# Gather-index preparation in the edge aggregation moved from GpSimd to VectorE, with the semaphores between Pool and VectorE rearranged

A Trainium2 kernel in raw Bass, reviewed for correctness before it was run.

## The reference

~~~python
import numpy as np
import jax
import jax.numpy as jnp
def _softmax(x, axis=-1):
    return jax.nn.softmax(x, axis=axis)
def _gelu(x):
    return jax.nn.gelu(x, approximate=True)
def _silu(x):
    return jax.nn.silu(x)
def _sigmoid(x):
    return jax.nn.sigmoid(x)
def _layernorm(x, axis=-1, eps=1e-05):
    m = jnp.mean(x, axis=axis, keepdims=True)
    v = jnp.var(x, axis=axis, keepdims=True)
    return (x - m) / jnp.sqrt(v + eps)
def _scatter_add(tgt, idx, src, axis=0):
    return tgt.at[idx].add(src)
def _segment_sum(src, seg, n):
    return jax.ops.segment_sum(src, seg, n)
kernel_name = 'mk_gps_d1_gnn_r8_a391cb'
def setup_inputs(seed: int=0):
    np.random.seed(seed)
    _w = jnp.asarray
    def _rec_inputs():
        import jax
        import jax.numpy as jnp
        _gk = jax.random.key(seed)
        x = -5.39e-05 + 0.9998 * jax.random.normal(jax.random.fold_in(_gk, 1), (12500, 256), jnp.float32)
        _s = jax.random.randint(jax.random.fold_in(_gk, 2), (100000,), 0, 12500, jnp.int32)
        _d = jax.random.randint(jax.random.fold_in(_gk, 3), (100000,), 0, 12500, jnp.int32)
        _loop = jnp.arange(12500, dtype=jnp.int32)
        src = jnp.concatenate([_s, _d, _loop])
        dst = jnp.concatenate([_d, _s, _loop])
        _o = jnp.argsort(dst, stable=True)
        src = src[_o]
        dst = dst[_o]
        return (x, src, dst)
    x, src, dst = _rec_inputs()
    def _L0_gnn_setup():
        import jax, jax.numpy as jnp
        import numpy as np
        NUM_NODES = 12500
        IN_CH = 256
        HIDDEN = 128
        OUT_CH = 256
        NUM_EDGES = 400000
        def gcn_conv(x, W, b, src, dst, num_nodes):
            h = x @ W
            loop = jnp.arange(num_nodes, dtype=src.dtype)
            s = jnp.concatenate([src, loop])
            d = jnp.concatenate([dst, loop])
            deg = jax.ops.segment_sum(jnp.ones_like(d, dtype=h.dtype), d, num_segments=num_nodes)
            dinv = jnp.where(deg > 0, jax.lax.rsqrt(deg), 0.0)
            norm = dinv[s] * dinv[d]
            msg = h[s] * norm[:, None]
            out = jax.ops.segment_sum(msg, d, num_segments=num_nodes)
            return out + b
        key = jax.random.key(seed)
        k1, k2, k3, k4 = jax.random.split(key, 4)
        edge_index = jax.random.randint(k1, (2, NUM_EDGES), 0, NUM_NODES, dtype=jnp.int64)
        node_features = jax.random.normal(k2, (NUM_NODES, IN_CH), dtype=jnp.float32)
        W1 = jax.random.normal(k3, (IN_CH, HIDDEN), dtype=jnp.float32) * (1.0 / np.sqrt(IN_CH))
        b1 = jnp.zeros((HIDDEN,), dtype=jnp.float32)
        W2 = jax.random.normal(k4, (HIDDEN, OUT_CH), dtype=jnp.float32) * (1.0 / np.sqrt(HIDDEN))
        b2 = jnp.zeros((OUT_CH,), dtype=jnp.float32)
        return {'node_features': node_features, 'W1': W1, 'b1': b1, 'W2': W2, 'b2': b2, 'edge_index': edge_index}
    _L0_gnn_all = _L0_gnn_setup()
    _L0_gnn_in = {k: v for k, v in _L0_gnn_all.items() if k in ('W1', 'b1', 'W2', 'b2')}
    del _L0_gnn_all
    def _L0_mix_setup():
        import jax, jax.numpy as jnp
        import numpy as np
        N, F, C, H = (32, 512, 256, 8)
        D = C // H
        EPS_ATTN = 1e-06
        EPS_LN = 1e-05
        def layer_norm(x, g, b):
            mu = jnp.mean(x, axis=-1, keepdims=True)
            var = jnp.var(x, axis=-1, keepdims=True)
            return (x - mu) * jax.lax.rsqrt(var + EPS_LN) * g + b
        key = jax.random.key(seed)
        ks = jax.random.split(key, 8)
        s = 1.0 / np.sqrt(C)
        return {'x': jax.random.normal(ks[0], (N, F, C), jnp.float32), 'Wqkv': jax.random.uniform(ks[1], (3 * C, C), jnp.float32, -s, s), 'ln1_g': jnp.ones((C,), jnp.float32), 'ln1_b': jnp.zeros((C,), jnp.float32), 'W1': jax.random.uniform(ks[2], (C, C), jnp.float32, -s, s), 'b1': jax.random.uniform(ks[3], (C,), jnp.float32, -s, s), 'W2': jax.random.uniform(ks[4], (C, C), jnp.float32, -s, s), 'b2': jax.random.uniform(ks[5], (C,), jnp.float32, -s, s), 'ln2_g': jnp.ones((C,), jnp.float32), 'ln2_b': jnp.zeros((C,), jnp.float32)}
    _L0_mix_all = _L0_mix_setup()
    _L0_mix_in = {k: v for k, v in _L0_mix_all.items() if k in ('Wqkv', 'ln1_g', 'ln1_b', 'W1', 'b1', 'W2', 'b2', 'ln2_g', 'ln2_b')}
    del _L0_mix_all
    def _L0_ffn_setup():
        import jax, jax.numpy as jnp
        import numpy as np
        B, S, D, E, H, K = (4, 512, 256, 8, 512, 2)
        key = jax.random.key(seed)
        ks = jax.random.split(key, 6)
        x = jax.random.normal(ks[0], (B, S, D), jnp.float32)
        Wg = jax.random.normal(ks[1], (D, E), jnp.float32) * 0.02
        bg = jnp.zeros((E,), jnp.float32)
        W1 = jax.random.normal(ks[2], (E, D, H), jnp.float32) * 0.02
        b1 = jnp.zeros((E, H), jnp.float32)
        W2 = jax.random.normal(ks[3], (E, H, D), jnp.float32) * 0.02
        b2 = jnp.zeros((E, D), jnp.float32)
        return {'x': x, 'Wg': Wg, 'bg': bg, 'W1': W1, 'b1': b1, 'W2': W2, 'b2': b2}
    _L0_ffn_all = _L0_ffn_setup()
    _L0_ffn_in = {k: v for k, v in _L0_ffn_all.items() if k in ('Wg', 'bg', 'W1', 'b1', 'W2', 'b2')}
    del _L0_ffn_all
    return {'x': x, 'src': src, 'dst': dst, 'L0_gnn_W1': _L0_gnn_in['W1'], 'L0_gnn_b1': _L0_gnn_in['b1'], 'L0_gnn_W2': _L0_gnn_in['W2'], 'L0_gnn_b2': _L0_gnn_in['b2'], 'L0_mix_Wqkv': _L0_mix_in['Wqkv'], 'L0_mix_ln1_g': _L0_mix_in['ln1_g'], 'L0_mix_ln1_b': _L0_mix_in['ln1_b'], 'L0_mix_W1': _L0_mix_in['W1'], 'L0_mix_b1': _L0_mix_in['b1'], 'L0_mix_W2': _L0_mix_in['W2'], 'L0_mix_b2': _L0_mix_in['b2'], 'L0_mix_ln2_g': _L0_mix_in['ln2_g'], 'L0_mix_ln2_b': _L0_mix_in['ln2_b'], 'L0_ffn_Wg': _L0_ffn_in['Wg'], 'L0_ffn_bg': _L0_ffn_in['bg'], 'L0_ffn_W1': _L0_ffn_in['W1'], 'L0_ffn_b1': _L0_ffn_in['b1'], 'L0_ffn_W2': _L0_ffn_in['W2'], 'L0_ffn_b2': _L0_ffn_in['b2']}
def reference(x, src, dst, L0_gnn_W1, L0_gnn_b1, L0_gnn_W2, L0_gnn_b2, L0_mix_Wqkv, L0_mix_ln1_g, L0_mix_ln1_b, L0_mix_W1, L0_mix_b1, L0_mix_W2, L0_mix_b2, L0_mix_ln2_g, L0_mix_ln2_b, L0_ffn_Wg, L0_ffn_bg, L0_ffn_W1, L0_ffn_b1, L0_ffn_W2, L0_ffn_b2):
    import jax
    import jax.numpy as jnp
    def _L0_gnn_ref(node_features, W1, b1, W2, b2, edge_index):
        import jax, jax.numpy as jnp
        import numpy as np
        NUM_NODES = 12500
        IN_CH = 256
        HIDDEN = 128
        OUT_CH = 256
        NUM_EDGES = 400000
        def gcn_conv(x, W, b, src, dst, num_nodes):
            h = x @ W
            loop = jnp.arange(num_nodes, dtype=src.dtype)
            s = jnp.concatenate([src, loop])
            d = jnp.concatenate([dst, loop])
            deg = jax.ops.segment_sum(jnp.ones_like(d, dtype=h.dtype), d, num_segments=num_nodes)
            dinv = jnp.where(deg > 0, jax.lax.rsqrt(deg), 0.0)
            norm = dinv[s] * dinv[d]
            msg = h[s] * norm[:, None]
            out = jax.ops.segment_sum(msg, d, num_segments=num_nodes)
            return out + b
        src, dst = (edge_index[0], edge_index[1])
        x = gcn_conv(node_features, W1, b1, src, dst, NUM_NODES)
        x = jax.nn.relu(x)
        x = gcn_conv(x, W2, b2, src, dst, NUM_NODES)
        return x
    def _L0_mix_ref(x, Wqkv, ln1_g, ln1_b, W1, b1, W2, b2, ln2_g, ln2_b):
        import jax, jax.numpy as jnp
        import numpy as np
        N, F, C, H = (32, 512, 256, 8)
        D = C // H
        EPS_ATTN = 1e-06
        EPS_LN = 1e-05
        def layer_norm(x, g, b):
            mu = jnp.mean(x, axis=-1, keepdims=True)
            var = jnp.var(x, axis=-1, keepdims=True)
            return (x - mu) * jax.lax.rsqrt(var + EPS_LN) * g + b
        n, f, c = x.shape
        qkv = jnp.einsum('nfc,oc->nfo', x, Wqkv)
        q, k, v = jnp.split(qkv, 3, axis=-1)
        q = q.reshape(n, f, H, D)
        k = k.reshape(n, f, H, D)
        v = v.reshape(n, f, H, D)
        q = jax.nn.elu(q) + 1.0
        k = jax.nn.elu(k) + 1.0
        kv = jnp.einsum('nshd,nshm->nhmd', k, v)
        ksum = jnp.sum(k, axis=1)
        z = 1.0 / (jnp.einsum('nlhd,nhd->nlh', q, ksum) + EPS_ATTN)
        t = jnp.einsum('nlhd,nhmd,nlh->nlhm', q, kv, z)
        t = t.reshape(n, f, c)
        x1 = layer_norm(t + x, ln1_g, ln1_b)
        h = jax.nn.gelu(jnp.einsum('nfc,oc->nfo', x1, W1) + b1, approximate=False)
        y = jnp.einsum('nfc,oc->nfo', h, W2) + b2
        return layer_norm(y + x1, ln2_g, ln2_b)
    def _L0_ffn_ref(x, Wg, bg, W1, b1, W2, b2):
        import jax, jax.numpy as jnp
        import numpy as np
        B, S, D, E, H, K = (4, 512, 256, 8, 512, 2)
        Bv, Sv, Dv = x.shape
        gate_scores = x @ Wg + bg
        _, idx = jax.lax.top_k(gate_scores, K)
        mask = jax.nn.one_hot(idx, E, dtype=x.dtype).sum(axis=-2)
        xf = x.reshape(-1, Dv)
        mf = mask.reshape(-1, E)
        h = jax.nn.gelu(jnp.einsum('td,edh->teh', xf, W1) + b1[None], approximate=False)
        y = jnp.einsum('teh,ehd->ted', h, W2) + b2[None]
        out = jnp.einsum('ted,te->td', y, mf)
        return out.reshape(Bv, Sv, Dv)
    edge_index = jnp.stack([src, dst])
    xn = _layernorm(x, axis=-1)
    x = x + _L0_gnn_ref(xn, L0_gnn_W1, L0_gnn_b1, L0_gnn_W2, L0_gnn_b2, edge_index) + _L0_mix_ref(xn[None], L0_mix_Wqkv, L0_mix_ln1_g, L0_mix_ln1_b, L0_mix_W1, L0_mix_b1, L0_mix_W2, L0_mix_b2, L0_mix_ln2_g, L0_mix_ln2_b)[0]
    x = x + _L0_ffn_ref(_layernorm(x, axis=-1)[None], L0_ffn_Wg, L0_ffn_bg, L0_ffn_W1, L0_ffn_b1, L0_ffn_W2, L0_ffn_b2)[0]
    return x
_drawn_inputs = setup_inputs
def setup_inputs(seed=0):
    import zlib
    import numpy as np
    out = dict(_drawn_inputs(seed))
    spreads = {'L0_gnn_b1': (0.0, 0.279),
     'L0_gnn_b2': (0.0, 0.1),
     'L0_mix_ln1_g': (1.0, 0.2),
     'L0_mix_ln1_b': (0.0, 0.1),
     'L0_mix_ln2_g': (1.0, 0.2),
     'L0_mix_ln2_b': (0.0, 0.1),
     'L0_ffn_bg': (0.0, 0.1),
     'L0_ffn_b1': (0.0, 0.456),
     'L0_ffn_b2': (0.0, 0.1)}
    factors = {'L0_mix_Wqkv': 7.707, 'L0_mix_b1': 6.372, 'L0_mix_b2': 2.686}
    for name, (base, spread) in spreads.items():
        noise = np.random.default_rng([zlib.crc32(name.encode()), seed]).standard_normal(out[name].shape)
        drawn = base * np.exp(spread * noise) if base else spread * noise
        out[name] = jnp.asarray(drawn.astype(out[name].dtype))
    for name, factor in factors.items():
        out[name] = (out[name] * factor).astype(out[name].dtype)
    return out
~~~

## The kernel before

This version passed the check below.

Parts that the change does not touch are left out, as marked.

~~~python
from contextlib import ExitStack
import concourse.bass as bass
from concourse import mybir
F32 = mybir.dt.float32
BF16 = mybir.dt.bfloat16
I32 = mybir.dt.int32
ALU = mybir.AluOpType
ACT = mybir.ActivationFunctionType
AX = mybir.AxisListType
DVE_ONLY = (mybir.EngineType.DVE,)
PE_ONLY = (mybir.EngineType.PE,)
ds = bass.ds
P = 125
ROWS16 = 112
EPS_LN = 1e-5
EPS_ATTN = 1e-6
class Steps:
    def __init__(self, eng, sem, base, per_body):
        self.eng, self.sem, self.base, self.n, self.per_body = eng, sem, base, 0, per_body
    def did(self, ins):
        ins.then_inc(self.sem, 1)
        self.n += 1
# ... lines 23 to 35 left out
class Kernel:
# ... lines 37 to 46 left out
    def sb(self, name, shape, dt=F32):
        return self.ctx.enter_context(self.nc.sbuf_tensor(name, shape, dt))
    def sem(self, name):
        self.phase_sems.append(self.nc.alloc_semaphore(name=name))
# ... lines 51 to 56 left out
    def dram(self, name, shape, dt=F32):
        return self.nc.dram_tensor(name, shape, dt, kind="Internal").ap()
# ... lines 59 to 86 left out
    def allocate(self):
        NT, ET, EPT, F, C = self.NT, self.ET, self.EPT, self.F, self.C
        self.bank = [self.ctx.enter_context(self.nc.psum_tensor(f"bank{i}", [128, 512], F32)) for i in range(8)]
# ... lines 90 to 93 left out
        self.rows = self.rows_flat[0:P, :].rearrange("p (a f) -> p a f", f=F)
        self.srcT = self.sb("srcT", [P, ET], I32)
        self.dstT = self.sb("dstT", [P, ET])
        self.DPAD = 20
# ... lines 98 to 113 left out
        NE, H = self.t["ffn_W1"].shape[1], self.t["ffn_W1"].shape[3]
# ... lines 115 to 125 left out
        self.W1_in = self.sem("W1_in")
        self.idx = [self.sb(f"idx{b}", [P, EPT], I32) for b in range(2)]
        self.onehot = [self.sb(f"onehot{b}", [P, EPT, P]) for b in range(2)]
        self.zeros = self.sb("zeros", [P, C])
        self.held = self.sb("held", [1, 2])
        self.zeros_made, self.slots_zeroed = self.sem("zeros_made"), self.sem("slots_zeroed")
        self.epsc = self.sb("eps_ln", [P, 1])
# ... lines 133 to 148 left out
    def pair_rows(self, ap, n):
        return ap[ds(n * P, 2 * P), :].rearrange("(b p) c -> p b c", p=P)
    def tile_rows(self, ap, n):
        return ap[ds(n * P, P), :]
    def setup(self):
        nc, t, NT, ET, EPT = self.nc, self.t, self.NT, self.ET, self.EPT
# ... lines 155 to 159 left out
        NBLK = ET // 100
# ... lines 161 to 183 left out
        with nc.Block() as block:
# ... lines 185 to 195 left out
            def _(pool):
# ... lines 197 to 207 left out
                pool.wait_ge(idn, 2)
                nc.gpsimd.memset(self.held[:, :], 0.0).then_inc(made, 1)
                pool.wait_ge(made, 6)
            @block.tensor
# ... lines 212 to 235 left out
            def _(dve):
# ... lines 237 to 239 left out
                n = 0
                for a, out in enumerate((self.srcT, self.dstT)):
                    for b0 in range(0, NBLK, 4):
                        k = min(4, NBLK - b0) * 100
# ... lines 244 to 294 left out
    def project(self):
        nc, t, NT, EPT, F, C = self.nc, self.t, self.NT, self.EPT, self.F, self.C
        s = {k: self.sem("p1_" + k) for k in (
            "stats", "var", "ln", "rstd", "xn", "xn_turned", "xnT", "h", "h1", "hot", "hist", "zeroed", "counted")}
        RX = 4
        x_in = [self.sem(f"p1_x_in{b}") for b in range(RX)]
# ... lines 301 to 304 left out
        st = [small[:, 8 * b:8 * b + 6] for b in range(2)]
        mv = [small[:, 16 + 4 * b:18 + 4 * b] for b in range(2)]
        rstd = [small[:, 24 + b:25 + b] for b in range(2)]
        xnT, zer, ohl, ohh = self.xnT, self.zer, self.ohl, self.ohh
        turn, hbank, hist = self.bank[0:2], self.bank[2:4], self.bank[4]
        with nc.Block() as block:
            @block.sync
            def _(sp):
                def load(n, slot, r):
                    if not isinstance(n, int) or n >= RX:
                        sp.wait_ge(s["xn"], n - (RX - 1))
                    move_rows(sp, xb[slot], self.tile_rows(t["x"], n), x_in[slot])
                def store(n, slot, r):
                    sp.wait_ge(s["xn"], n + 1)
                    move_rows(sp, self.tile_rows(self.d_xn, n), xn[slot % 2], xn_st[slot % 2])
                def store_turned(n, slot, r):
                    sp.wait_ge(s["xnT"], n + 1)
                    sp.dma_start(self.d_xnT[ds(n, 1), :, :].rearrange("a p f -> (a p) f"),
                                 xnT[slot % 2].rearrange("p k n -> p (k n)")).then_inc(xT_st[slot % 2], 16)
                self.pipeline(sp, [(0, load), (RX - 1, store), (RX, store_turned)], NT, RX)
                for par in range(2):
                    sp.wait_ge(xn_st[par], 32 * (NT // 2))
                    sp.wait_ge(xT_st[par], 16 * (NT // 2))
            @block.vector
            def _(dve):
                nc.vector.memset(zer, 0.0).then_inc(s["zeroed"], 1)
                dve.sem_inc(s["hist"], 2)
                def stats(n, slot, r):
                    par = slot % 2
                    dve.wait_ge(x_in[slot], r * 32 + 32)
                    nc.vector.bn_stats(st[par], xb[slot]).then_inc(s["stats"], 1)
                    dve.wait_ge(s["hist"], n + 1)
                    nc.vector.tensor_tensor(ohl[par], spread(self.lo[:, ds(n * EPT, EPT)], 1, P), self.lo_is,
                                            ALU.is_equal).then_inc(s["hot"], 1)
                    dve.wait_ge(s["stats"], n + 1)
                    nc.vector.tensor_tensor(ohh[par], spread(self.hi[:, ds(n * EPT, EPT)], 1, NT), self.hi_is,
                                            ALU.is_equal).then_inc(s["hot"], 1)
                    nc.vector.bn_aggr(mv[par], st[par]).then_inc(s["var"], 1)
                def norm(n, slot, r):
                    par = slot % 2
                    dve.wait_ge(s["rstd"], n + 1)
                    if not isinstance(n, int) or n > 1:
                        dve.wait_ge(s["xn_turned"], n - 1)
                        dve.wait_ge(xn_st[par], (r * 2 + slot // 2) * 32)
                    nc.vector.tensor_scalar(xn[par], xb[slot], mv[par][:, 0:1], rstd[par], ALU.subtract,
                                            ALU.mult).then_inc(s["xn"], 1)
                self.pipeline(dve, [(0, stats), (1, norm)], NT, RX)
                dve.wait_ge(s["hist"], NT + 2)
                nc.vector.tensor_scalar(self.dinv[:, :], hist[0:P, 0:NT], 1.0, None, ALU.add).then_inc(s["counted"], 1)
                dve.wait_ge(s["counted"], 1)
            @block.tensor
            def _(pe):
                pe.wait_ge(s["zeroed"], 1)
                nc.tensor.matmul(hist[0:P, 0:NT], zer[:, 0:P], zer[:, 0:NT], start=True, stop=False, skip_group_check=True)
                def turned(n, par, r):
                    pe.wait_ge(s["xn"], n + 1)
                    for k in range(2):
                        mm = nc.tensor.transpose(turn[par][:, k * P:(k + 1) * P], xn[par][:, k * 128:(k + 1) * 128],
                                                 self.ident[0:P, 0:P])
                    mm.then_inc(s["xn_turned"], 1)
                def counts(n, par, r):
                    pe.wait_ge(s["hot"], n * 2 + 2)
                    for e in range(EPT):
                        mm = nc.tensor.matmul(hist[0:P, 0:NT], ohl[par][:, :, e], ohh[par][:, :, e], start=False,
                                              stop=False, skip_group_check=True)
                    mm.then_inc(s["hist"], 1)
                def h1(n, par, r):
                    pe.wait_ge(s["xnT"], n + 1)
                    for k in range(2):
                        mm = nc.tensor.matmul(hbank[par][0:P, 0:F], xnT[par][:, k, :], self.gW1[:, k, :],
                                              start=(k == 0), stop=(k == 1))
                    mm.then_inc(s["h"], 1)
                self.pipeline(pe, [(0, counts), (1, turned), (2, h1)], NT)
            @block.scalar
            def _(act):
                nc.scalar.preload_act_table_set("natural_log_exp_and_others")
                def inverse(n, par, r):
                    act.wait_ge(s["var"], n + 1)
                    self.inverse_std(act, rstd[par], mv[par][:, 1:2], s["ln"], n + 1, s["rstd"])
                def keep_turned(n, par, r):
                    act.wait_ge(s["xn_turned"], n + 1)
                    if not isinstance(n, int) or n > 1:
                        act.wait_ge(xT_st[par], r * 16)
                        act.wait_ge(s["h"], n - 1)
                    nc.scalar.activation(xnT[par], turn[par][:, 0:2 * P].rearrange("p (k n) -> p k n", k=2),
                                         ACT.Copy).then_inc(s["xnT"], 1)
                def keep_h1(n, par, r):
                    act.wait_ge(s["h"], n + 1)
                    nc.scalar.activation(self.nodes1[0:P, ds(n * F, F)], hbank[par][0:P, 0:F], ACT.Copy).then_inc(s["h1"], 1)
                self.pipeline(act, [(0, inverse), (1, keep_turned), (2, keep_h1)], NT)
                act.wait_ge(s["h1"], NT)
    def scale_nodes(self):
        nc, NT, F = self.nc, self.NT, self.F
        dinv_made, cleared, scaled, stored = self.sem("dinv_made"), self.sem("aggT_cleared"), self.sem("g1_scaled"), self.sem("g1_stored")
        CH = 10
        W = NT // CH
        g1 = self.nodes1[0:P, :].rearrange("p (n f) -> p n f", f=F)
        table = self.t_g1.rearrange("(n p) f -> p n f", p=P)
        def scale(eng, c):
            w = slice(c * W, (c + 1) * W)
            eng.tensor_tensor(g1[:, w, :], g1[:, w, :], spread(self.dinv[:, w], 2, F),
                              ALU.mult).then_inc(scaled, 1)
        with nc.Block() as block:
            @block.gpsimd
            def _(pool):
                nc.gpsimd.memset(self.aggT[:, :], 0.0).then_inc(cleared, 1)
                pool.wait_ge(cleared, 1)
            @block.scalar
            def _(act):
                nc.scalar.activation(self.dinv[:, :], self.dinv[:, :], ACT.Sqrt).then_inc(dinv_made, 1)
            @block.vector
            def _(dve):
                dve.wait_ge(dinv_made, 1)
                nc.vector.reciprocal(self.dinv[:, :], self.dinv[:, :]).then_inc(dinv_made, 1)
                dve.wait_ge(dinv_made, 2)
                for c in range(CH):
                    scale(nc.vector, c)
            @block.sync
            def _(sp):
                for c in range(CH):
                    w = slice(c * W, (c + 1) * W)
                    sp.wait_ge(scaled, c + 1)
                    for a, b in ((0, ROWS16), (ROWS16, P)):
                        sp.dma_start(table[a:b, w, :], g1[a:b, w, :]).then_inc(stored, 16)
                sp.wait_ge(stored, 32 * CH)
    def aggregate(self, name, table, beside=None):
        nc, NT, EPT = self.nc, self.NT, self.EPT
        SL, WB = self.SLOTS, 2
        idx, onehot, window = self.idx, self.onehot, self.bank[0:WB]
        got = [self.sem(f"{name}_row{k}") for k in range(SL)]
        indexed, hot, summed, added = (self.sem(f"{name}_{k}") for k in ("indexed", "hot", "summed", "added"))
        with self.nc.Block() as block:
            @block.gpsimd
            def _(pool):
                with pool.Fori(0, NT // 2) as i:
                    for par in range(2):
                        n = i * 2 + par
                        pool.wait_ge(summed, n * EPT + EPT)
                        nc.gpsimd.tensor_copy(idx[par][:, :], self.srcT[:, ds(n * EPT, EPT)]).then_inc(indexed, 1)
                        pool.wait_ge(indexed, n * 2 + 1)
                        nc.gpsimd.tensor_tensor(self.held[:, 0:1], self.held[:, 1:2], self.held[:, 1:2],
                                                ALU.add).then_inc(indexed, 1)
                        for e in range(EPT):
                            k = par * EPT + e
                            nc.gpsimd.indirect_dma_start(
                                self.rows[:, k, :], None, table,
                                bass.IndirectOffsetOnAxis(ap=idx[par][:, e:e + 1], axis=0)).then_inc(got[k], 16)
            @block.tensor
            def _(pe):
                if beside:
                    beside.pe_start(pe)
                def pair(i):
                    for par in range(2):
                        n = i * 2 + par
                        pe.wait_ge(hot, n + 1)
                        for e in range(EPT):
                            k = par * EPT + e
                            pe.wait_ge(got[k], (i + 1) * 16)
                            pe.wait_ge(added, n * EPT + (e + 1))
                            nc.tensor.matmul(window[k % WB][:, 0:P], self.rows[:, k, :], onehot[par][:, e, :],
                                             start=True, stop=True).then_inc(summed, 1)
                            if beside:
                                beside.pe(pe, n, par, i, e)
                pair(0)
                with pe.Fori(1, NT // 2) as i:
                    pair(i)
                if beside:
                    beside.pe_end(pe)
            @block.vector
            def _(dve):
                dve.sem_inc(summed, SL)
                dve.sem_inc(added, WB)
                def hots(n, par):
                    nc.vector.tensor_tensor(onehot[par][:, :, :], spread(self.iota[:, 0:P], 1, EPT),
                                            spread(self.dstT[:, ds(n * EPT, EPT)], 2, P),
                                            ALU.is_equal).then_inc(hot, 1)
                def group(n, par, r, more):
                    _, starts = nc.values_load_multi_w_load_instructions(
                        self.winstart[0:1, ds(n * self.DPAD, self.DPAD)], engines=DVE_ONLY, min_val=0, max_val=self.N,
                        skip_runtime_bounds_check_because="clamped to [0, N] when made")
                    if more:
                        dve.wait_ge(summed, n * EPT + SL)
                        hots(n + 1, 1 - par)
                    for e in range(EPT):
                        k = par * EPT + e
                        dve.wait_ge(summed, n * EPT + (e + 1 + SL))
                        dve.wait_ge(added, n * EPT + (e + WB))
                        at = self.aggT[:, ds(starts[e], P)]
                        nc.vector.tensor_tensor(at, at, window[k % WB][:, 0:P], ALU.add).then_inc(added, 1)
                        if beside:
                            beside.dve(dve, n, par, r, e)
                if beside:
                    beside.dve_start(dve)
                hots(0, 0)
                group(0, 0, 0, True)
                group(1, 1, 0, True)
                with dve.Fori(1, NT // 2 - 1) as i:
                    group(i * 2, 0, i, True)
                    group(i * 2 + 1, 1, i, True)
                group(NT - 2, 0, NT // 2 - 1, True)
                group(NT - 1, 1, NT // 2 - 1, False)
                dve.wait_ge(added, self.ET + WB)
                if beside:
                    beside.dve_end(dve)
            if beside:
                @block.sync
                def _(sp):
                    beside.sync(sp)
                @block.scalar
                def _(act):
                    beside.scalar(act)
    def strays(self, name, table):
        nc, NT, ET = self.nc, self.NT, self.ET
        W = 4 * P
        NQ = NT // 4
        hot_flat, dst = (self.onehot[b][:, :, :].rearrange("p a b -> p (a b)") for b in range(2))
        take = self.carve(hot_flat)
        hot, column, rel = take(W), take(W), take(1)
        dst_in, ready, row, indexed, chain, hots, summed, added = (self.sem(f"{name}_{k}") for k in (
            "dst_in", "columns", "row", "indexed", "chain", "hot", "summed", "added"))
        def if_any(eng, engine):
            count = nc.values_load_multi_w_load_instructions(
                self.stray_count[0:1, 0:4], engines=(engine,), min_val=0, max_val=self.E,
                skip_runtime_bounds_check_because="a count of edges")[1][0]
            return eng.If(count > 0)
        with nc.Block() as block:
            @block.sync
            def _(sp):
                sp.dma_start(dst[:, 0:ET], self.d_stray).then_inc(dst_in, 16)
                sp.wait_ge(dst_in, 16)
            @block.gpsimd
            def _(pool):
                nc.gpsimd.iota(column, pattern=[[1, W]], base=0, channel_multiplier=0,
                               allow_small_or_imprecise_dtypes=True).then_inc(ready, 1)
                pool.wait_ge(ready, 1)
                with if_any(pool, mybir.EngineType.Pool):
                    with pool.Fori(0, ET) as j:
                        pool.wait_ge(summed, j * NQ + 1)
                        nc.gpsimd.tensor_copy(self.idx[0][:, 0:1], self.srcT[:, ds(j, 1)]).then_inc(indexed, 1)
                        pool.wait_ge(indexed, j * 2 + 1)
                        nc.gpsimd.tensor_tensor(self.held[:, 0:1], self.held[:, 1:2], self.held[:, 1:2],
                                                ALU.add).then_inc(indexed, 1)
                        nc.gpsimd.indirect_dma_start(
                            self.rows[:, 0, :], None, table,
                            bass.IndirectOffsetOnAxis(ap=self.idx[0][:, 0:1], axis=0)).then_inc(row, 16)
            @block.tensor
            def _(pe):
                with if_any(pe, mybir.EngineType.PE):
                    with pe.Fori(0, ET) as j:
                        with pe.Fori(0, NQ) as q:
                            pe.wait_ge(row, j * 16 + 16)
                            pe.wait_ge(hots, j * NQ + q + 1)
                            nc.tensor.matmul(self.bank[0][:, 0:W], self.rows[:, 0, :], hot, start=True,
                                             stop=True).then_inc(summed, 1)
            @block.vector
            def _(dve):
                for sem in (summed, chain, added):
                    dve.sem_inc(sem, 1)
                with if_any(dve, mybir.EngineType.DVE):
                    dve.wait_ge(dst_in, 16)
                    dve.wait_ge(ready, 1)
                    with dve.Fori(0, ET) as j:
                        dve.wait_ge(chain, j * (NQ + 1) + 1)
                        nc.vector.tensor_copy(rel, dst[:, ds(j, 1)]).then_inc(chain, 1)
                        with dve.Fori(0, NQ) as q:
                            n = j * NQ + q
                            dve.wait_ge(chain, n + j + 2)
                            nc.vector.tensor_tensor(hot, column, rel.broadcast_to((P, W)), ALU.is_equal).then_inc(hots, 1)
                            dve.wait_ge(hots, n + 1)
                            nc.vector.tensor_scalar(rel, rel, float(W), None, ALU.subtract).then_inc(chain, 1)
                            dve.wait_ge(summed, n + 2)
                            dve.wait_ge(added, n + 1)
                            at = self.aggT[:, ds(q * W, W)]
                            nc.vector.tensor_tensor(at, at, self.bank[0][:, 0:W], ALU.add).then_inc(added, 1)
    def load_experts(self, sp):
        t, NE, H, C = self.t, self.NE, self.H, self.C
        W = self.W1e.rearrange("p (e w) -> p e w", e=NE)
        sp.dma_start(W[:, :, 0:2 * H], t["ffn_W1"].rearrange("p e k h -> p e (k h)")).then_inc(self.W1_in, 16)
        sp.dma_start(W[:, :, 2 * H:self.WE], t["ffn_b1"]).then_inc(self.W1_in, 16)
        sp.dma_start(self.b2e, spread(t["ffn_b2"].rearrange("e c -> (e c)"), 0, P)).then_inc(self.W1_in, 16)
    def load_W2(self, sp, e0, e1):
        w = self.H // 128 * self.C
        sp.dma_start(self.W2e[:, e0 * w:e1 * w], self.t["ffn_W2"].rearrange("p e c d -> p (e c d)")[:, e0 * w:e1 * w])\
            .then_inc(self.W2_in, 16)
    def zero_slots(self, sp):
        self.zero_dmas = 2 * self.PARTS
        w = self.STP // 2
        sp.wait_ge(self.zeros_made, 1)
        for xs in self.d_xs:
            rows = xs.rearrange("(j p) c -> p j c", p=P)
            for z in range(2):
                sp.dma_start(rows[:, z * w:(z + 1) * w, :],
                             spread(self.zeros[0:P, :], 1, w)).then_inc(self.slots_zeroed, 16)
    def between(self):
        nc, NT, F = self.nc, self.NT, self.F
        G = 4
        joined, biased, ready, turned, kept, brought = (self.sem("p3_" + k) for k in (
            "joined", "biased", "ready", "turned", "kept", "brought"))
        stored = [self.sem(f"p3_stored{b}") for b in range(2)]
        flat = self.rows_flat[0:P, :]
        a1 = [flat[:, b * G * F:(b + 1) * G * F].rearrange("p (g f) -> p g f", g=G) for b in range(2)]
        g2 = [flat[:, (2 + b) * G * F:(3 + b) * G * F].rearrange("p (g f) -> p g f", g=G) for b in range(2)]
        take = self.carve(self.work)
        agg = [take(G * P) for _ in range(2)]
        table = self.t_g2.rearrange("(n p) f -> p n f", p=P)
        NG = NT // G
        sums, turns = self.bank[0:2], self.bank[2:4]
        def over(eng, A, B):
            A(0, 0, 0)
            with eng.Fori(0, (NG - 1) // 2) as i:
                A(i * 2 + 1, 1, i)
                B(i * 2, 0, i)
                A(i * 2 + 2, 0, i + 1)
                B(i * 2 + 1, 1, i)
            B(NG - 1, 0, (NG - 1) // 2)
        with nc.Block() as block:
            @block.tensor
            def _(pe):
                def A(g, par, r):
                    pe.wait_ge(biased, g + 1)
                    pe.wait_ge(brought, g + 1)
                    for k in range(G):
                        nc.tensor.matmul(sums[par][0:P, k * F:(k + 1) * F], agg[par][:, k * P:(k + 1) * P],
                                         self.ident[:, :], start=True, stop=False, skip_group_check=True)
                        mm = nc.tensor.matmul(sums[par][0:P, k * F:(k + 1) * F], self.ident[0:P, 0:P],
                                              self.nodes1[0:P, ds((g * G + k) * F, F)], start=False, stop=True,
                                              skip_group_check=True)
                    mm.then_inc(joined, 1)
# ... lines 633 to 640 left out
            def _(dve):
                dve.sem_inc(biased, 2)
                dve.sem_inc(kept, 2)
                def group(g, par, r, first):
                    d = spread(self.dinv[:, ds(g * G, G)], 2, F)
                    dve.wait_ge(joined, g + 1)
                    for k in range(G):
                        ins = nc.vector.scalar_tensor_tensor(
                            out=a1[par][:, k, :], in0=sums[par][0:P, k * F:(k + 1) * F],
                            scalar=self.dinv[:, ds(g * G + k, 1)], in1=self.gb1[:, :], op0=ALU.mult, op1=ALU.add)
                    ins.then_inc(biased, 1)
                    dve.wait_ge(biased, g + 3)
# ... lines 653 to 664 left out
            def _(act):
                def bring(g, par, r):
                    if not isinstance(g, int) or g > 1:
                        act.wait_ge(joined, g - 1)
                    nc.scalar.activation(agg[par], self.aggT[:, ds(g * (G * P), G * P)], ACT.Copy).then_inc(brought, 1)
                def keep(g, par, r):
                    act.wait_ge(turned, g + 1)
                    act.wait_ge(brought, g + 1)
                    nc.scalar.activation(self.aggT[:, ds(g * (G * P), G * P)], turns[par][:, 0:G * P],
                                         ACT.Copy).then_inc(kept, 1)
                self.pipeline(act, [(0, bring), (2, keep)], NG)
                act.wait_ge(kept, NG + 2)
            @block.sync
            def _(sp):
                def store(g, par):
                    sp.wait_ge(ready, g + 1)
                    for a, b in ((0, ROWS16), (ROWS16, P)):
                        sp.dma_start(table[a:b, ds(g * G, G), :], g2[par][a:b, :, :]).then_inc(stored[par], 16)
                with sp.Fori(0, (NG - 1) // 2) as i:
                    for par in range(2):
# ... lines 685 to 688 left out
    def gate(self, part, mover=None):
# ... lines 690 to 693 left out
        RX = 8
# ... lines 695 to 703 left out
        RS = 4
# ... lines 705 to 709 left out
        with nc.Block() as block:
# ... lines 711 to 739 left out
            def _(act):
                nc.scalar.preload_act_table_set("natural_log_exp_and_others")
                def bring(n, slot, r):
                    par = slot % 2
                    if not isinstance(n, int) or n > 1:
                        act.wait_ge(s["gnn"], n - 1)
                    nc.scalar.activation(agg[par], self.aggT[:, ds((n + n0) * P, P)], ACT.Copy).then_inc(s["brought"], 1)
                def inverse(n, slot, r):
                    act.wait_ge(s["var"], n + 1)
# ... lines 749 to 786 left out
            def _(dve):
                def x2_stats(n, slot, r):
# ... lines 789 to 793 left out
                    dve.wait_ge(s["gnn"], n + 1)
                    nc.vector.scalar_tensor_tensor(out=x2[slot], in0=gbank[par][0:P, 0:C], scalar=self.dinv[:, ds(n + n0, 1)],
                                                   in1=xb[slot], op0=ALU.mult, op1=ALU.add).then_inc(s["x2"], 1)
                    dve.wait_ge(s["x2"], n + 1)
# ... lines 798 to 810 left out
                def scored(n, slot, r):
                    dve.wait_ge(s["score"], n + 1)
                    nc.vector.tensor_tensor(self.gates[:, ds((n + n0) * NE, NE)], sbank[slot % 2][0:P, 0:NE], self.bg[:, :],
                                            ALU.add).then_inc(s["scored"], 1)
                self.pipeline(dve, [(0, x2_stats), (2, norm), (6, scored)], NT, RX)
# ... lines 816 to 915 left out
    def experts(self, part, mover):
        nc, C, ST, NE, H = self.nc, self.C, self.STP, self.NE, self.H
        PER = 4
        HC = H // 128
        s = {k: self.sem(f"p8_{part}_{k}") for k in ("turned", "xT", "W1", "h", "hT", "y", "kept")}
        RX = 8
# ... lines 922 to 931 left out
        WE = self.WE
        last = (mover.pairs * PER) // RX * RX
        def expert_ids(engines, r):
            return nc.values_load_multi_w_load_instructions(
                self.eid[0:1, ds((r + part * (ST // 2)) * 4, 4)], engines=engines, min_val=0, max_val=NE - 1,
                skip_runtime_bounds_check_because="a count of experts, held below their number when made")[1]
        with nc.Block() as block:
            @block.sync
# ... lines 940 to 957 left out
            def _(pe):
# ... lines 959 to 979 left out
                def output(n, slot, r):
# ... lines 981 to 988 left out
                    for c in range(HC):
                        mm = nc.tensor.matmul(out, hT[par][:, c * P:(c + 1) * P], self.W2e[:, ds(e * (HC * C) + c * C, C)],
                                         start=(c == 0), stop=(c == HC - 1))
                    mm.then_inc(s["y"], 1)
# ... lines 993 to 1011 left out
            def _(dve):
                def weights(n, slot, r):
# ... lines 1014 to 1016 left out
                    if not isinstance(n, int) or n > 1:
                        dve.wait_ge(s["h"], n - 1)
                        dve.wait_ge(s["hT"], (n - 1) * HC)
                    nc.vector.tensor_copy(W1s[par], self.W1e[:, ds(self.ids[par] * WE, WE)]).then_inc(s["W1"], 1)
                def keep(n, slot, r):
                    par = slot % 2
# ... lines 1023 to 1025 left out
                    if not isinstance(n, int) or n >= RX:
                        dve.wait_ge(y_st[slot // 2], r * 32)
                    nc.vector.tensor_tensor(yb[slot], ybank[par][0:P, 0:C], self.b2e[:, ds(self.kept_ids[par] * C, C)],
                                            ALU.add).then_inc(s["kept"], 1)
                self.pipeline(dve, [(0, weights), (2, keep)] + mover.vector_stages(PER, RX), ST, RX, last)
class Mover:
    def __init__(self, k, part, name):
# ... lines 1033 to 1035 left out
        self.x_in, self.indirect, self.stored = ([k.sem(f"{name}_{n}{b}") for b in range(2)] for n in (
            "x_in", "indirect", "stored"))
        self.indexed = k.sem(name + "_indexed")
        self.take = k.carve(k.onehot[1][:, :, :].rearrange("p a b -> p (a b)"))
        self.take_more = k.carve(k.rows_flat[:, 2 * k.WE:])
        small = k.carve(k.work[:, 4000:4200])
        self.idx = [small(4)[0:P].bitcast(I32).rearrange("p (k b) -> p k b", b=2) for _ in range(2)]
    def pair(self, take):
        return take(2 * self.k.C)[0:P].rearrange("p (b c) -> p b c", c=self.k.C)
# ... lines 1045 to 1050 left out
    def slots_of(self, pool, m, b):
        k = self.k
        k.nc.gpsimd.tensor_copy(self.idx[b], k.slots[:, :, ds(m * 2 + self.first, 2)]).then_inc(self.indexed, 1)
        pool.wait_ge(self.indexed, m * 2 + 1)
    def hold(self):
        k = self.k
        k.nc.gpsimd.tensor_tensor(k.held[:, 0:1], k.held[:, 1:2], k.held[:, 1:2], ALU.add).then_inc(self.indexed, 1)
    def by_slot(self, b, k, h):
        return bass.IndirectOffsetOnAxis(ap=self.idx[b][:, k, h:h + 1], axis=0)
    def uses(self, b):
        return len(range(b, self.pairs, 2))
# ... lines 1062 to 1090 left out
class Combine(Mover):
    def __init__(self, k, part, out):
        super().__init__(k, part, f"combine{part}")
        self.out = out
        self.summed, self.done = k.sem(f"combine{part}_summed"), k.sem(f"combine{part}_done")
        self.ya, self.yb = ([self.pair(self.take) for _ in range(2)] for _ in range(2))
        self.x2 = [self.pair(self.take_more) for _ in range(2)]
# ... lines 1098 to 1110 left out
    def vector_stages(self, per, ring):
        k = self.k
        def add(m, b, r):
            k.nc.vector.wait_ge(self.indirect[b], r * 64 + 64)
            k.nc.vector.tensor_tensor(self.ya[b], self.ya[b], self.yb[b], ALU.add).then_inc(self.summed, 1)
            k.nc.vector.wait_ge(self.x_in[b], r * 32 + 32)
            k.nc.vector.wait_ge(self.summed, m + 1)
            k.nc.vector.tensor_tensor(self.x2[b], self.x2[b], self.ya[b], ALU.add).then_inc(self.done, 1)
        return [(per, self.every(per, ring, add))]
# ... lines 1120 to 1130 left out
class KeyValueSums:
    def __init__(self, k):
        self.k = k
        self.s = {n: k.sem("kv_" + n) for n in ("k", "v", "kmin", "kexp", "kf", "v_kept", "summed", "ready", "kept")}
        self.ins = [k.sem(f"kv_in{b}") for b in range(2)]
        take = k.carve(k.work)
# ... lines 1137 to 1141 left out
    def sync(self, sp):
        k = self.k
        def load(n, par):
            sp.dma_start(self.xnT[par].rearrange("p a n -> p (a n)"),
                         k.d_xnT[ds(n, 1), :, :].rearrange("a p f -> (a p) f")).then_inc(self.ins[par], 16)
        load(0, 0)
        load(1, 1)
# ... lines 1149 to 1158 left out
    def pe(self, pe, n, par, r, e):
# ... lines 1160 to 1167 left out
        if e == 9:
            pe.wait_ge(s["kf"], n + 1)
            pe.wait_ge(s["v_kept"], n + 1)
            for a in range(2):
                last = mm(self.acc[:, a * 129:(a + 1) * 129], self.kf[:, a * 128:(a + 1) * 128], self.v[:, a, :],
                          start=False, stop=False, skip_group_check=True)
            last.then_inc(s["summed"], 1)
    def scalar(self, act):
        k, s, nc = self.k, self.s, self.k.nc
        nc.scalar.preload_act_table_set("exp_and_others")
        act.wait_ge(s["ready"], 2)
        def tile(n):
# ... lines 1180 to 1182 left out
            if not isinstance(n, int):
                act.wait_ge(s["summed"], n)
            nc.scalar.activation(self.v[:, :, 0:128], self.vb[0:P, 0:k.C].rearrange("p (a m) -> p a m", a=2),
                                 ACT.Copy).then_inc(s["v_kept"], 1)
# ... lines 1187 to 1203 left out
    def dve_end(self, dve):
        k, nc = self.k, self.k.nc
        dve.wait_ge(self.s["summed"], k.NT)
        for a in range(2):
            for h in range(4):
# ... lines 1209 to 1212 left out
class Mixer:
    FIRST_STEPS, SECOND_STEPS = 6, 5
# ... lines 1215 to 1238 left out
    def sync(self, sp):
        k = self.k
        def load(n, par):
            move_rows(sp, self.xn[par], k.tile_rows(k.d_xn, n), self.ins[par])
            sp.dma_start(self.xnT[par].rearrange("p a n -> p (a n)"),
                         k.d_xnT[ds(n, 1), :, :].rearrange("a p f -> (a p) f")).then_inc(self.ins[par], 16)
        def load_x(n, par):
            move_rows(sp, self.x[par], k.tile_rows(k.t["x"], n), self.x_in[par])
# ... lines 1247 to 1439 left out
_NAMES = {"x": "x", "src": "src", "dst": "dst", "gnn_W1": "L0_gnn_W1", "gnn_b1": "L0_gnn_b1", "gnn_W2": "L0_gnn_W2",
# ... lines 1441 to 1458 left out
def kernel(**inputs):
# ... lines 1460 to 1464 left out
    for name, given in _NAMES.items():
        a = _np.ascontiguousarray(_laid_out(name, _np.asarray(inputs[given])))
        arrays[f"in_{name}"] = a
        t[name] = nc.dram_tensor(f"in_{name}", a.shape, mybir.dt.from_np(a.dtype), kind="ExternalInput").ap()
    out = nc.dram_tensor("out_0", arrays["in_x"].shape, F32, kind="ExternalOutput").ap()
# ... lines 1470 to 1473 left out
~~~

## The change

The aggregation gathers source rows by indirect DMA, and GpSimd used to copy each node tile's 17 index columns into `idx[par]` before issuing the gathers. The change gives that copy to VectorE, which already waits for the tile's row slots to come free before it builds the one-hot matrices. GpSimd then only waits for `indexed`, runs its small `held` instruction and issues the gathers. The aim is to take a copy and its completion wait off the Pool queue, which is busy generating descriptors.

~~~diff
--- before.py
+++ after.py
@@ -431,20 +431,19 @@
         nc, NT, EPT = self.nc, self.NT, self.EPT
         SL, WB = self.SLOTS, 2
         idx, onehot, window = self.idx, self.onehot, self.bank[0:WB]
         got = [self.sem(f"{name}_row{k}") for k in range(SL)]
-        indexed, hot, summed, added = (self.sem(f"{name}_{k}") for k in ("indexed", "hot", "summed", "added"))
+        indexed, held, hot, summed, added = (self.sem(f"{name}_{k}") for k in (
+            "indexed", "held", "hot", "summed", "added"))
         with self.nc.Block() as block:
             @block.gpsimd
             def _(pool):
                 with pool.Fori(0, NT // 2) as i:
                     for par in range(2):
                         n = i * 2 + par
-                        pool.wait_ge(summed, n * EPT + EPT)
-                        nc.gpsimd.tensor_copy(idx[par][:, :], self.srcT[:, ds(n * EPT, EPT)]).then_inc(indexed, 1)
-                        pool.wait_ge(indexed, n * 2 + 1)
+                        pool.wait_ge(indexed, n + 1)
                         nc.gpsimd.tensor_tensor(self.held[:, 0:1], self.held[:, 1:2], self.held[:, 1:2],
-                                                ALU.add).then_inc(indexed, 1)
+                                                ALU.add).then_inc(held, 1)
                         for e in range(EPT):
                             k = par * EPT + e
                             nc.gpsimd.indirect_dma_start(
                                 self.rows[:, k, :], None, table,
@@ -477,14 +476,17 @@
                 def hots(n, par):
                     nc.vector.tensor_tensor(onehot[par][:, :, :], spread(self.iota[:, 0:P], 1, EPT),
                                             spread(self.dstT[:, ds(n * EPT, EPT)], 2, P),
                                             ALU.is_equal).then_inc(hot, 1)
+                def indices(n, par):
+                    nc.vector.tensor_copy(idx[par][:, :], self.srcT[:, ds(n * EPT, EPT)]).then_inc(indexed, 1)
                 def group(n, par, r, more):
                     _, starts = nc.values_load_multi_w_load_instructions(
                         self.winstart[0:1, ds(n * self.DPAD, self.DPAD)], engines=DVE_ONLY, min_val=0, max_val=self.N,
                         skip_runtime_bounds_check_because="clamped to [0, N] when made")
                     if more:
                         dve.wait_ge(summed, n * EPT + SL)
+                        indices(n + 1, 1 - par)
                         hots(n + 1, 1 - par)
                     for e in range(EPT):
                         k = par * EPT + e
                         dve.wait_ge(summed, n * EPT + (e + 1 + SL))
@@ -494,8 +496,9 @@
                         if beside:
                             beside.dve(dve, n, par, r, e)
                 if beside:
                     beside.dve_start(dve)
+                indices(0, 0)
                 hots(0, 0)
                 group(0, 0, 0, True)
                 group(1, 1, 0, True)
                 with dve.Fori(1, NT // 2 - 1) as i:
~~~

## The check

The check is the build for the chip, then a run in the instruction-level simulator with its race detector on. The run must end, and the outputs must be finite and agree with the reference within bounds. The ways it can end:

A. it passes
B. a data race: two accesses to the same memory (SBUF, PSUM or DRAM) that nothing orders, a PSUM bank conflict among them
C. a semaphore race: a wait that different increments can meet, or an increment or clear that is not ordered with a wait and can change what the wait sees
D. deadlock or hang: instructions wait on each other for ever, whether the build finds the cycle, the simulator stops, or the run times out
E. NaN or inf turns up in an output or on the way
F. wrong values: finite, but they differ from the reference by more than the check allows
G. a read of memory that was never written or still holds another tile's data, or an access out of bounds
H. the build refuses the kernel: no space, an operand or instruction that the hardware rules do not allow, or a check of the builder such as low-precision accumulation
I. the chip stops the program with an error

## The review, before the run

Sizes: 212500 edges in tiles of 125 give ET = 1700, NT = 100 and EPT = 17. `k = par * EPT + e` reaches 33, so SLOTS is taken as 34.

**Counts on `indexed`.** VectorE increments once in `indices(0, 0)` and once in each `group(n, ..., True)` for n = 0..98, which makes 100. Pool waits for `n + 1`, at most 100. VectorE is now the only producer, so no wait can be met by a foreign increment. Safe.

**`idx[par]`.** `indices(n + 1, 1 - par)` overwrites indices last used by group n-1. It stands behind `dve.wait_ge(summed, n * EPT + SL)`. With 34 pre-added, that means 17n matmuls are done, so groups 0..n-1 are finished. Each of those matmuls waited for `got[k]`, so the gathers had read their indices. VectorE write to Pool read is ordered by `pool.wait_ge(indexed, n + 1)`. Safe.

**`rows` slots.** Pool no longer waits on `summed`, but the order is transitive. `indices(n)` runs after `summed >= (n-1)*17 + 34`, so groups through n-2 are done, and that covers the last readers of this parity. The old wait, `n * EPT + EPT`, gave the same bound. `got[k]` has one gather in flight per slot. Safe.

**Deadlock.** Group n already waits, edge by edge, for all its own matmuls. The wait that opens group n+1 is therefore met at once, and gathers for n+2 follow. `indices(0, 0)` needs nothing from Pool or PE. `beside.dve_start` preceded `hots(0, 0)` before as well. No cycle.

**Operands and values.** The copy is int32 to int32 on the same 125 partitions. Indices are below 12500, exact in fp32. The dynamic slice `ds(n * EPT, EPT)` has the same form as the one `hots` uses on `dstT`. One more offset on VectorE beside the loaded window starts is a small register risk. `srcT` is only read here. Numerics are unchanged.

**`held`.** This deserves the least trust. Every trip Pool writes `self.held[:, 0:1]`, always the same element.

Before the change this instruction incremented `indexed`, and the next trip's `pool.wait_ge(indexed, n * 2 + 1)` needed 2n earlier increments plus the new copy. The write of trip n-1 was therefore known complete before trip n wrote. `strays` and `Mover.hold` with `slots_of` keep that doubled count.

Now the instruction increments the new semaphore `held`, and no line waits on it. Pool's only wait is on VectorE's count.

A way round through other engines does not help. `indices(n)` is issued at the head of group n-1 and depends only on matmuls through group n-2. Even if trip n-1's gathers count as following its `held` write, their completion reaches Pool only through `indices(n+1)`, two trips on. For trips 0 and 1, `indices(1, 1)` depends on no gather at all.

So consecutive writes to `held[:, 0:1]` are separated by Pool program order alone. The Trainium skill page on GPSIMD says that completion of one Pool instruction does not hold back the next, and that consecutive Pool instructions are no barrier between cores. This tile is one partition, so one core writes both times and nothing reads column 0. The stored value is harmless on the chip.

The question is whether the detector accepts program order for a same-engine write after write. The kernel waits on same-engine hazards throughout: `dve.wait_ge(hots, n + 1)` in `strays` guards a plain write after read. The doubled count had hardly any other purpose than to order `held`. Both suggest that an observed completion is required.

**Semaphore clearing.** The last `held` increment is unobserved, but the last second increment of `indexed` was too in the passing version.

Chances: A 39%, B 52%, C 3%, D 2%, E 0.5%, F 1%, G 1%, H 1%, I 0.5%.

Forecast: B

## The result

The version failed with a data race.

~~~text
RaceCondition: Single-core race (core 0)
WRITE(held) without proper synchronization with prior op WRITE(held) which is Pool instruction #15, but this WRITE is only synchronized with Pool instructions through #14.
Prior Instruction I-1063 :  PL TensorTensor wait:S[agg1_indexed]>=R[Pool_tmp_1060] out=[dt.float32@held_set:[[2, 1], [1, 1]]] in=[dt.float32@held_set+1:[[2, 1], [1, 1]], dt.float32@held_set+1:[[2, 1], [1, 1]]] op=AluOpType.add  update:S[agg1_held]++1
Current Instruction I-1118 :  PL TensorTensor wait:S[agg1_indexed]>=R[Pool_tmp_1115] out=[dt.float32@held_set:[[2, 1], [1, 1]]] in=[dt.float32@held_set+1:[[2, 1], [1, 1]], dt.float32@held_set+1:[[2, 1], [1, 1]]] op=AluOpType.add  update:S[agg1_held]++1
~~~

## The repair

A later version passed the same check. Against the failing version:

~~~diff
--- before.py
+++ after.py
@@ -435,18 +435,19 @@
         indexed, held, hot, summed, added = (self.sem(f"{name}_{k}") for k in (
             "indexed", "held", "hot", "summed", "added"))
         with self.nc.Block() as block:
             @block.gpsimd
             def _(pool):
                 with pool.Fori(0, NT // 2) as i:
                     for par in range(2):
                         n = i * 2 + par
                         pool.wait_ge(indexed, n + 1)
+                        pool.wait_ge(held, n + 1)
                         nc.gpsimd.tensor_tensor(self.held[:, 0:1], self.held[:, 1:2], self.held[:, 1:2],
                                                 ALU.add).then_inc(held, 1)
                         for e in range(EPT):
                             k = par * EPT + e
                             nc.gpsimd.indirect_dma_start(
                                 self.rows[:, k, :], None, table,
                                 bass.IndirectOffsetOnAxis(ap=idx[par][:, e:e + 1], axis=0)).then_inc(got[k], 16)
             @block.tensor
             def _(pe):
@@ -465,18 +466,19 @@
                             if beside:
                                 beside.pe(pe, n, par, i, e)
                 pair(0)
                 with pe.Fori(1, NT // 2) as i:
                     pair(i)
                 if beside:
                     beside.pe_end(pe)
             @block.vector
             def _(dve):
+                dve.sem_inc(held, 1)
                 dve.sem_inc(summed, SL)
                 dve.sem_inc(added, WB)
                 def hots(n, par):
                     nc.vector.tensor_tensor(onehot[par][:, :, :], spread(self.iota[:, 0:P], 1, EPT),
                                             spread(self.dstT[:, ds(n * EPT, EPT)], 2, P),
                                             ALU.is_equal).then_inc(hot, 1)
                 def indices(n, par):
                     nc.vector.tensor_copy(idx[par][:, :], self.srcT[:, ds(n * EPT, EPT)]).then_inc(indexed, 1)
                 def group(n, par, r, more):
~~~

## Which parts matter

Each of these was run through the same check:

- only the part of the repair at lines 444 to 444 (from `nc.gpsimd.tensor_tensor(self.held[:, 0:1], self.held[:, 1:2], self.hel`) of the failing version: deadlocked ("DeadlockException: Deadlock detected! / simulate(): machine quiescent with 8 timeline(s) still parked — deadlock: /   core 0 I-1064: parked on SemWait { wait: SyncWait { sync_type: semaphore, id: 150, ant_name: Some("agg1_held"), wait_mode: sem_ge_reg, wait_value: None, wait_reg: Some("Pool_tmp_1060") }, receive_overhead_ns: 35 }")
- only the part of the repair at lines 474 to 474 (from `dve.sem_inc(summed, SL)`) of the failing version: failed with a data race, as before

## Why

**The fault.** Every trip of Pool's loop writes the same element, `self.held[:, 0:1]`. After the change nothing makes one trip's write wait until the previous trip's write has completed.

In the passing version this write incremented `indexed`, and so did the copy in front of it. Trip n waited with `pool.wait_ge(indexed, n * 2 + 1)`. Earlier trips supply at most 2n increments: n copies and n `held` writes. Trip n's own copy is the one more. The wait therefore could not pass until every earlier `held` write had completed.

The change separates the two counts. `indices` on VectorE increments `indexed`, and Pool waits for `n + 1` of those. The `held` write now ends in `.then_inc(held, 1)`, and no line waits on the semaphore `held`.

**No indirect order.** A detour through the other engines arrives too late. `indices(n)` is issued in `group(n - 1, ...)` behind `summed` at 17(n-1) + 34. With 34 added at the start, this covers matmuls of groups 0 to n-2 only. Whatever trip n-1's gathers prove therefore reaches Pool at trip n+1, not at trip n. At the very start `group(0, ...)` waits for `summed` at 34, which the initial increment already gives, so `indices(1, 1)` depends on no work of Pool's loop.

**The message.** Both instructions are Pool TensorTensor writes to the same element of `held_set`. Each waits only on `agg1_indexed` and updates only `agg1_held`. The prior write is Pool instruction #15, and the current one is synchronised through #14, so exactly that write is unobserved. The two wait registers differ, which fits the two `par` copies in the loop body. The trip is not printed, and #14 and #15 cannot be counted out from the code shown.

**The repair.** Two lines work together.

- `pool.wait_ge(held, n + 1)` makes Pool observe its own earlier writes.
- `dve.sem_inc(held, 1)` supplies one increment at the start. Trip n then needs 1 + n, which means all n earlier writes have completed, and trip 0 can pass.

The runs of the parts show that both are needed. In code order the waiter, `pool.wait_ge(held, n + 1)`, stands before the holder, the `tensor_tensor` that increments `held`. With the wait alone, trip 0 needs 1 and has 0, because the only increment lies behind that wait on the same engine. That run reports an instruction parked on `agg1_held`. No gather is then issued, so PE and VectorE cannot go on. With `dve.sem_inc(held, 1)` alone nobody waits on `held`, and the race is reported as before.

The repair is a true order between the two writes, not merely a change that hides them from the checker. Waiting for `n` without the initial increment should give the same order (not run).

**Not involved.** The move of the index copy to VectorE and the one-hot building stay as they were in the repaired version, which passes. The counts on `indexed`, `idx` and `rows` needed no repair.

**Not settled.** The evidence does not say what the `held` instruction is for, nor what the detector took as synchronising Pool through #14. The failing run names only `agg1`.

## On a chip

Harm on a chip is unlikely and was not run: in the lines shown every write stores the same sum of `held[:, 1:2]`, which setup clears to zero, and nothing shown reads column 0, so either order leaves the same value. The Trainium skill's page on GPSIMD says that completion of one Pool instruction does not hold back the next, so program order alone is no wait for completion, but its warning concerns partitions written by a different core; it has each core start the next instruction once it finishes its share of the last, and here there is one partition. This rests on the code and that page; lines left out could hold another reader.

## The review in hindsight

The review named the cause and chose the right letter, at 52%. The deciding step was to ask what the old doubled count had ordered besides the copy, and then to look for a wait on its replacement: "Now the instruction increments the new semaphore `held`, and no line waits on it." It then closed the way round through the other engines by showing that gather completion reaches Pool two trips on, one too late.

The 39% left on passing came from one open question, whether the detector accepts program order on one engine for a write after a write. One of the two points it cited, `dve.wait_ge(hots, n + 1)`, guards a write after a read, so it was only an analogy. The other, the doubled count, was nearer: `strays` and the Mover still make Pool's count include the `held` write.

## What to carry to other kernels

When a semaphore shared by two instructions is split or one producer moves to another engine, list every access the old count ordered, and find for each the new wait that does so. An increment that no wait observes orders nothing, and here the detector did not accept program order on Pool for two writes to one element, even though the value was the same. When an engine is made to wait on its own increments, check the first trip: if the wait can be met only by an increment that stands behind it on that engine, the engine waits for itself.
